# A change to a kernel

A Trainium2 kernel in Tile. Each change is traced through the code before it is run; then its result is given, and at the end why.

## The inputs

From the reference program:

~~~python
kernel_name = 'mk_conv_preact_d4_conv_nchw128_3cdb8c'
~~~

The reference program's inputs, by name, type and shape:

~~~text
x: float32 [2, 128, 56, 56]
L0_conv_w_qkv: float32 [384, 128]
L0_conv_w_proj: float32 [128, 128]
L0_conv_b_proj: float32 [128]
L0_conv_ln_g: float32 [128]
L0_conv_ln_b: float32 [128]
L1_conv_weight: float32 [128, 128, 3, 3]
L1_conv_bias: float32 [128]
L2_conv_router_w: float32 [512, 8]
L2_conv_w1: float32 [8, 512, 2048]
L2_conv_w2: float32 [8, 1024, 512]
L3_conv_f_in_w: float32 [512, 128]
L3_conv_f_conv_w: float32 [256, 4]
L3_conv_f_conv_b: float32 [256]
L3_conv_f_xproj_w: float32 [40, 256]
L3_conv_f_dt_w: float32 [256, 8]
L3_conv_f_dt_b: float32 [256]
L3_conv_f_Alog: float32 [256, 16]
L3_conv_f_D: float32 [256]
L3_conv_f_out_w: float32 [128, 256]
L3_conv_b_in_w: float32 [512, 128]
L3_conv_b_conv_w: float32 [256, 4]
L3_conv_b_conv_b: float32 [256]
L3_conv_b_xproj_w: float32 [40, 256]
L3_conv_b_dt_w: float32 [256, 8]
L3_conv_b_dt_b: float32 [256]
L3_conv_b_Alog: float32 [256, 16]
L3_conv_b_D: float32 [256]
L3_conv_b_out_w: float32 [128, 256]
L3_conv_fuse_w: float32 [128, 256]
L3_conv_ln_w: float32 [128]
L3_conv_ln_b: float32 [128]
~~~

## The kernel

This version passes the check below. Parts that the changes do not touch are left out, as marked.

~~~python
from contextlib import ExitStack
import concourse.bass as bass
import concourse.tile as tile
from concourse import mybir
from concourse.masks import make_identity
from concourse._compat import with_exitstack
F32 = mybir.dt.float32
AF = mybir.ActivationFunctionType
ALU = mybir.AluOpType
AX = mybir.AxisListType
PSUM = bass.MemoryType.PSUM
EXP_LN = "natural_log_exp_and_others"
P = 128
NB = 2
HW = 56
N = HW * HW
BLK = 448
NBLK = N // BLK
ROWS = BLK // HW
T = 112
NT = BLK // T
class Net:
    def __init__(self, ctx, tc, a):
        self.tc, self.nc, self.a = tc, tc.nc, a
        nc = self.nc
        self.const = ctx.enter_context(tc.tile_pool(name="const", bufs=1))
        self.small = ctx.enter_context(tc.tile_pool(name="small", bufs=3))
        self.x = self.const.tile([P, NB, N], F32, name="x")
        self.stats = [None] * NB
        xs = a["x"].rearrange("b c h w -> b c (h w)")
        half = 4 * BLK
        for b in range(NB):
            nc.sync.dma_start(self.x[:, b, :half], xs[b, :, :half])
            nc.scalar.dma_start(self.x[:, b, half:], xs[b, :, half:])
        self.ident = self.const.tile([P, P], F32, name="ident")
        make_identity(nc, self.ident)
        self.group = self.const.tile([P, P], F32, name="group")
        nc.gpsimd.memset(self.group, 0.25)
        g3 = self.group.rearrange("p (g k) -> p g k", k=4)
        nc.gpsimd.affine_select(
            out=g3, in_=g3, compare_op=ALU.is_ge, fill=0.0, base=0, pattern=[[-4, 32], [0, 4]], channel_multiplier=1
        )
        nc.gpsimd.affine_select(
            out=g3, in_=g3, compare_op=ALU.is_ge, fill=0.0, base=3, pattern=[[4, 32], [0, 4]], channel_multiplier=-1
        )
        self.eps = self.const.tile([P, 1], F32, name="eps")
        nc.gpsimd.memset(self.eps, 1e-5)
        self.ones = self.const.tile([1, T], F32, name="ones")
        nc.gpsimd.memset(self.ones, 1.0)
# ... lines 50 to 56 left out
        nc.scalar.activation(out, t, AF.Exp, scale=-0.5)
# ... lines 58 to 60 left out
    def column(self, name):
        v = self.a[name]
        n = v.shape[0] // P
        t = self.const.tile([P, n], F32, name=f"c_{name}")
        self.nc.gpsimd.dma_start(t, v.rearrange("(m p) -> p m", p=P))
        return t
    def xb(self, b, k):
        return self.x[:, b, k * BLK : (k + 1) * BLK]
    def take_stats(self, b, k):
        if k == 0:
            self.stats[b] = self.small.tile([P, NBLK, 6], F32, name=f"st{b}", tag=f"st{b}")
        self.nc.vector.bn_stats(self.stats[b][:, k, :], self.xb(b, k))
    def group_norm(self, b, pool, tag):
        nc, small = self.nc, self.small
        mv = small.tile([P, 2], F32, name="gn_mv", tag="gn_mv")
        nc.vector.bn_aggr(mv, self.stats[b].rearrange("p k s -> p (k s)"))
        ps = pool.tile([P, 512], F32, name="gn_ps", tag=tag)
        nc.tensor.matmul(ps[:, 0:1], self.group, mv[:, 0:1], start=True, stop=True)
        mean = small.tile([P, 1], F32, name="gn_mean", tag="gn_mean")
        nc.vector.tensor_copy(mean, ps[:, 0:1])
        d = small.tile([P, 1], F32, name="gn_d", tag="gn_d")
        nc.vector.tensor_sub(d, mv[:, 0:1], mean)
        q = small.tile([P, 1], F32, name="gn_q", tag="gn_q")
        nc.vector.scalar_tensor_tensor(q, d, d, mv[:, 1:2], ALU.mult, ALU.add)
        ps2 = pool.tile([P, 512], F32, name="gn_ps2", tag=tag)
        nc.tensor.matmul(ps2[:, 0:1], self.group, q, start=True, stop=True)
        rstd = small.tile([P, 1], F32, name="gn_rstd", tag="gn_rstd")
        self.inverse_root(rstd, ps2[:, 0:1])
        return mean, rstd
    def normed(self, out, in_, mean_rstd):
        self.nc.vector.tensor_scalar(out, in_, mean_rstd[0], mean_rstd[1], ALU.subtract, ALU.mult)
    def transposed(self, out, in_, pool, tag):
        k, m = in_.shape
        ps = pool.tile([P, 512], F32, name="tr_ps", tag=tag)
        self.nc.tensor.transpose(ps[:m, :k], in_, self.ident[:k, :k])
        self.nc.vector.tensor_copy(out, ps[:m, :k])
    def layer_norm_onto(self, y, gain, bias, x, work, pool, tag):
        nc, small = self.nc, self.small
        st = small.tile([T, NT, 6], F32, name="ln_st", tag="ln_st")
        mv = small.tile([T, NT, 2], F32, name="ln_mv", tag="ln_mv")
# ... lines 101 to 103 left out
        rstd = small.tile([T, NT], F32, name="ln_rstd", tag="ln_rstd")
        self.inverse_root(rstd, mv[:, :, 1])
        yn = work.tile([T, NT, P], F32, name="ln_yn", tag="ln_yn")
        for t in range(NT):
            nc.vector.tensor_scalar(
                yn[:, t, :], y[:, t, :], mv[:, t, 0:1], rstd[:, t : t + 1], ALU.subtract, ALU.mult
            )
        ps = pool.tile([P, 512], F32, name="ln_ps", tag=tag)
        for t in range(NT):
            nc.tensor.transpose(ps[:, t * T : (t + 1) * T], yn[:, t, :], self.ident[:T, :T])
# ... lines 114 to 127 stand in the diff
        w = one.tile([P, 3, P], F32, name="w_qkv")
        nc.gpsimd.dma_start(w, a["L0_conv_w_qkv"].rearrange("(s o) c -> o s c", o=P))
        wp = one.tile([P, P], F32, name="w_proj")
        nc.gpsimd.dma_start(wp, a["L0_conv_w_proj"])
        bp = one.tile([1, P], F32, name="b_proj")
        nc.gpsimd.dma_start(bp, a["L0_conv_b_proj"].rearrange("(o c) -> o c", o=1))
        ln_g, ln_b = net.column("L0_conv_ln_g"), net.column("L0_conv_ln_b")
        wk = one.tile([P, heads, 2, 64], F32, name="wk")
        nc.gpsimd.memset(wk, 0.0)
        wk_ps = ps.tile([P, 512], F32, name="wk_ps", tag="mm")
# ... lines 138 to 141 left out
        net.transposed(wv, w[:, 2, :], ps, "mm")
        wpt = one.tile([P, P], F32, name="wpt")
        net.transposed(wpt, wp, ps, "mm")
# ... lines 145 to 148 left out
        va = one.tile([P, len(tiles), heads, 2 * hd], F32, name="va")
        nc.gpsimd.memset(va[:, :, :, hd:], 1.0)
        for b in range(NB):
            for k in range(NBLK):
                net.take_stats(b, k)
        image, qs, ks, atts = {}, {}, {}, {}
        def normalized(b):
            xn = one.tile([P, N], F32, name=f"xn{b}", tag="xn")
            net.normed(xn, net.x[:, b, :], net.group_norm(b, ps, "mm"))
            image[b] = xn
        def queries(b):
            xn = image[b]
            sums = net.small.tile([P, side, side], F32, name="ag_sum", tag="ag_sum")
            nc.vector.tensor_reduce(
                sums, xn.rearrange("p (a r s q) -> p a s r q", a=side, r=8, s=side), AX.XY, ALU.add
# ... lines 164 to 168 left out
            g_ps = ps.tile([P, 512], F32, name="g_ps", tag="mm")
# ... lines 170 to 175 left out
            for p in range(2):
                t_ps = ps.tile([P, 512], F32, name="t_ps", tag="mm")
# ... lines 178 to 224 left out
        def keys(b, p):
            for h in (2 * p, 2 * p + 1):
                ks[b, h] = kq.tile([P, N], F32, name=f"k{b}{h}", tag="k", bufs=4)
                for k in range(NBLK):
                    k_ps = ps.tile([P, 512], F32, name="k_ps", tag="mm")
                    cols = slice(k * BLK, (k + 1) * BLK)
                    nc.tensor.matmul(
                        k_ps[:, :BLK],
                        wk[:, h].rearrange("c j d -> c (j d)"),
                        image[b][:, cols],
                        start=True,
                        stop=True,
                    )
                    nc.scalar.copy(ks[b, h][:, cols], k_ps[:, :BLK])
                r = 64 * (h % 2) + hd
                nc.gpsimd.memset(ks[b, h][r : r + 1, :], 1.0)
        def values(b):
            for i in range(0, len(tiles), 4):
                v_ps = ps.tile([P, 512], F32, name="v_ps", tag="mm")
                some = tiles[i : i + 4]
                for n, (m, size) in enumerate(some):
                    nc.tensor.matmul(
                        v_ps[:size, n * P : (n + 1) * P], image[b][:, m : m + size], wv, start=True, stop=True
                    )
                size = some[0][1]
                nc.vector.tensor_copy(
                    va[:size, i : i + len(some), :, :hd],
                    v_ps[:size, : len(some) * P].rearrange("t (n h d) -> t n h d", h=heads, d=hd),
                )
        def maxima(b, p, k):
            q = qs[b, p]
            nmx = net.small.tile([T, NT, 2], F32, name="nmx", tag="nmx")
            for t in range(NT):
                t0 = k * BLK + t * T
                part = net.small.tile([T, 2, NBLK], F32, name="mx_part", tag="mx_part")
                for m in range(NBLK):
# ... lines 261 to 271 left out
            row = ps.tile([P, 512], F32, name="row_ps", tag="mm")
# ... lines 273 to 279 left out
        def attend(b, p, k):
            q = qs[b, p]
            cols = slice(k * BLK, (k + 1) * BLK)
            if p == 0 and k == 0:
                atts[b] = work.tile([P, N], F32, name=f"att{b}", tag="att", bufs=1)
            av = ps.tile([P, 512], F32, name="av", tag="av")
            for i, (m, size) in enumerate(tiles):
                sc = sc_ps.tile([P, 2, 512], F32, name="sc_b", tag="sc")
                for j in range(2):
                    nc.tensor.matmul(
                        sc[:size, j, :BLK], ks[b, 2 * p + j][:, m : m + size], q[:, cols], start=True, stop=True
                    )
                ex = work.tile([P, 2, BLK], F32, name="ex", tag="ex", bufs=3)
                nc.scalar.activation(ex[:size], sc[:size, :, :BLK], AF.Exp)
                for j in range(2):
                    nc.tensor.matmul(
                        av[64 * j : 64 * j + 64, :BLK],
                        va[:size, i, 2 * p + j, :],
                        ex[:size, j, :],
                        start=i == 0,
                        stop=i == len(tiles) - 1,
                    )
            for j in range(2):
# ... lines 303 to 306 left out
                nc.vector.tensor_tensor(atts[b][r, cols], av[64 * j : 64 * j + hd, :BLK], rec[r, :], ALU.mult)
        def project(b, k):
            y = ps.tile([P, 512], F32, name="y_ps", tag="mm")
# ... lines 310 to 314 left out
            net.layer_norm_onto(y3, ln_g, ln_b, net.xb(b, k), work, ps, "mm")
            net.take_stats(b, k)
        blocks = [(b, p, k) for b in range(NB) for p in range(2) for k in range(NBLK)]
        for i in range(len(blocks) + 1):
            if i < len(blocks):
                b, p, k = blocks[i]
# ... lines 321 to 323 left out
                if k == 0:
                    keys(b, p)
                maxima(b, p, k)
            if i > 0:
                b, p, k = blocks[i - 1]
                if p == 0 and k == 0:
                    values(b)
# ... lines 331 to 337 stand in the diff
    na = heads * agents
    tiles = [(m, min(P, N - m)) for m in range(0, N, P)]
    STEPS = len(tiles)
    SUM = 5
    with ExitStack() as ctx:
        one = ctx.enter_context(tc.tile_pool(name="l0_one", bufs=1))
        work = ctx.enter_context(tc.tile_pool(name="l0_work", bufs=2))
        ps = ctx.enter_context(tc.tile_pool(name="l0_ps", bufs=3, space=PSUM))
        def bank(name):
            t = ps.tile([P, 2, 512], F32, name=name, tag="sc")
            return t[:, 0, :]
        class Banks:
            def tile(self, shape, dtype, name, tag):
                return bank(name)
        banks = Banks()
# ... lines 353 to 358 left out
        ln_g, ln_b = net.column("L0_conv_ln_g"), net.column("L0_conv_ln_b")
        wk = one.tile([P, P], F32, name="wk")
        net.transposed(wk, w[:, 1, :], banks, "mm")
        wv = one.tile([P, P], F32, name="wv")
        net.transposed(wv, w[:, 2, :], banks, "mm")
        wpt = one.tile([P, P], F32, name="wpt")
        net.transposed(wpt, wp, banks, "mm")
        full = one.tile([P, P], F32, name="full")
# ... lines 367 to 380 stand in the diff
            nc.gpsimd.memset(m.agbd, 0.0)
            m.agt = one.tile([2 * agents, 2, P], F32, name=f"agt{b}")
            m.g = one.tile([P, na], F32, name=f"g{b}")
            images.append(m)
        def stats(m, k):
            net.take_stats(m.b, k)
        def norm(m):
# ... lines 388 to 394 stand in the diff
        def agents_of(m):
            flat = m.agbd.rearrange("p h a -> p (h a)")
            for h in range(heads):
                rows = slice(h * hd, (h + 1) * hd)
                nc.vector.tensor_scalar_mul(
                    m.agbd[rows, h, :], m.sums.rearrange("p a s -> p (a s)")[rows, :], 1.0 / 64.0
                )
        def agent_products(m):
            g_ps = ps.tile([P, 2, 512], F32, name="g_ps", tag="sc")
            flat = m.agbd.rearrange("p h a -> p (h a)")
            nc.tensor.matmul(g_ps[:, 0, :na], w[:, 0, :], flat, start=True, stop=True)
            for p in range(2):
                pair = m.agbd[:, 2 * p : 2 * p + 2, :].rearrange("p h a -> p (h a)")
                nc.tensor.transpose(g_ps[: 2 * agents, 1, p * P : (p + 1) * P], pair, net.ident)
            def fetch():
                nc.scalar.copy(m.g, g_ps[:, 0, :na])
                nc.scalar.copy(m.agt.rearrange("c p d -> c (p d)"), g_ps[: 2 * agents, 1, : 2 * P])
            return fetch
        def keys(m, k):
            cols = slice(k * BLK, (k + 1) * BLK)
            k_ps = bank("k_ps")
            nc.tensor.matmul(k_ps[:, :BLK], wk, m.xn[:, cols], start=True, stop=True)
            return lambda: nc.scalar.copy(m.k[:, cols], k_ps[:, :BLK])
        def values(m, i):
            some = tiles[i : i + 4]
            v_ps = bank("v_ps")
            for n, (at, size) in enumerate(some):
                nc.tensor.matmul(
                    v_ps[:size, n * P : (n + 1) * P], m.xn[:, at : at + size], wv, start=True, stop=True
                )
            size = some[0][1]
            return lambda: nc.scalar.copy(
                m.va[:size, i : i + len(some), :],
                v_ps[:size, : len(some) * P].rearrange("t (n d) -> t n d", d=P),
            )
        class Block:
            def __init__(self, m, k):
                self.m, self.k = m, k
            def q_scores(self):
                m = self.m
                s_ps = ps.tile([P, 2, 512], F32, name="s_ps", tag="sc")
                for i in range(NT):
                    t0 = self.k * BLK + i * T
                    half, j = divmod(i, 2)
                    nc.tensor.matmul(
                        s_ps[:T, half, j * na : (j + 1) * na], m.xn[:, t0 : t0 + T], m.g, start=True, stop=True
# ... lines 441 to 443 left out
                return lambda: nc.scalar.activation(e2, s_ps[:T, :, : 2 * na], AF.Exp, scale=scale)
            def q_softmax(self):
# ... lines 446 to 452 left out
            def q_turn(self):
# ... lines 454 to 464 left out
            def q_mix(self):
# ... lines 466 to 470 left out
            def score(self, i):
# ... lines 472 to 474 left out
                ex = work.tile([P, heads, BLK], F32, name="ex", tag="ex", bufs=5)
# ... lines 476 to 490 left out
            def average(self, i):
# ... lines 492 to 503 left out
                if i == STEPS - 1:
                    def fetch():
                        self.att = work.tile([P, BLK], F32, name="att", tag="att")
                        nc.scalar.copy(self.att, self.av[:, :BLK])
# ... lines 508 to 526 left out
            def project(self):
                y_ps = bank("y_ps")
# ... lines 529 to 534 left out
            def measure(self):
                nc.vector.tensor_tensor(self.y, self.y, bp.unsqueeze(1).to_broadcast([T, NT, P]), ALU.add)
                st = net.small.tile([T, NT, 6], F32, name="ln_st", tag="ln_st")
                self.mv = net.small.tile([T, NT, 2], F32, name="ln_mv", tag="ln_mv")
# ... lines 539 to 542 left out
            def normalize(self):
                rstd = net.small.tile([T, NT], F32, name="ln_rstd", tag="ln_rstd")
                net.inverse_root(rstd, self.mv[:, :, 1])
                for t in range(NT):
                    nc.vector.tensor_scalar(
# ... lines 548 to 552 left out
                        ALU.mult,
                    )
            def turn_back(self):
                z_ps = bank("z_ps")
                for t in range(NT):
                    nc.tensor.transpose(z_ps[:, t * T : (t + 1) * T], self.y[:, t, :], net.ident[:T, :T])
                def fetch():
                    z = work.tile([P, BLK], F32, name="z", tag="z")
                    nc.scalar.activation(z, z_ps[:, :BLK], AF.Identity, bias=ln_b, scale=ln_g)
                    x = net.xb(self.m.b, self.k)
                    nc.gpsimd.tensor_add(x, x, z)
                return fetch
            def restat(self):
                net.take_stats(self.m.b, self.k)
        def do(stage):
# ... lines 568 to 587 stand in the diff
            6: "project",
            8: "measure",
            10: "normalize",
            13: "turn_back",
            16: "restat",
        }
        ahead = {9: "q_scores", 11: "q_softmax", 15: "q_turn", 18: "q_mix"}
        rest = opening(images[1])
        E = mybir.EngineType
        with tc.manual_schedule(engines={E.PE, E.Activation, E.DVE}):
            nc.scalar.preload_act_table_set(EXP_LN)
# ... lines 599 to 604 stand in the diff
                    fetches = []
                    blk.score(i)
                    waiting.append((blk, i))
                    quota = 0 if i == 1 else 2 if i == 3 else 1
                    if n == 0 and i == 0:
                        quota = 0
                    for _ in range(quota):
                        if len(waiting) > 1:
                            who, at = waiting.pop(0)
                            fetches.append(who.average(at))
                    if i == 2 and prev:
                        prev.sum_up(STEPS // SUM - 1)
                    if i >= SUM + 2 and (i - 2) % SUM == 0:
                        blk.sum_up((i - 2) // SUM - 1)
                    stage = None
                    if i in after and prev:
                        stage = getattr(prev, after[i])
                    elif i in ahead and n + 1 < len(blocks):
                        stage = getattr(blocks[n + 1], ahead[i])
                    elif rest and i > 2:
                        stage = rest.pop(0)
                    if stage:
# ... lines 627 to 632 stand in the diff
            prev.sum_up(STEPS // SUM - 1)
# ... lines 634 to 641 stand in the diff
            aflat = asum.rearrange("t b k h -> t (b k h)")
            for n, (v, op, cmp, limit) in enumerate(
                (
                    (ends[:, 0].rearrange("p b k -> p (b k)"), ALU.max, ALU.is_gt, 1e20),
# ... lines 646 to 651 left out
                nc.vector.tensor_reduce(worst[:size, n : n + 1], v, AX.X, op)
                nc.vector.tensor_single_scalar(bad[:size, n : n + 1], worst[:size, n : n + 1], limit, cmp)
            total = net.small.tile([P, 1], F32, name="bad_sum", tag="bad_sum")
            nc.vector.tensor_reduce(total, bad, AX.X, ALU.add)
# ... lines 656 to 691 stand in the diff
    def __init__(self, net, keep):
        self.net, self.keep = net, keep
        self.experts, self.hidden = 8, 1024
        self.half = HW // 2
        self.tok = self.half * self.half
        self.toks = NB * self.tok
        self.nt = self.toks // T
# ... lines 699 to 705 stand in the diff
        I32 = mybir.dt.int32
        keep = self.keep
        self.xd = dram.tile([toks, 512], F32, name="xd")
        self.os = dram.tile([TILES * SLOTS, 512], F32, name="os")
        with tc.tile_pool(name="l2_route", bufs=1) as one, tc.tile_pool(
            name="l2_route_ps", bufs=2, space=PSUM
        ) as ps:
            rw = one.tile([P, 4, experts], F32, name="rw")
            nc.gpsimd.dma_start(rw, a["L2_conv_router_w"].rearrange("(c q) e -> c q e", q=4))
            shape = [T, nt, experts]
            def wide(v):
                return v.unsqueeze(2).to_broadcast(shape)
            rank = one.tile([T, experts], F32, name="rank")
            for e in range(experts):
                nc.gpsimd.memset(rank[:, e : e + 1], float(experts - e))
            rank3 = rank.unsqueeze(1).to_broadcast(shape)
            before = one.tile([T, T], F32, name="before")
# ... lines 723 to 728 left out
            step = one.tile([P, experts, nt], F32, name="step")
            nc.gpsimd.memset(step, 1.0)
            nc.gpsimd.memset(step[:, :, 0:1], 0.0)
# ... lines 732 to 736 left out
                return t
            count_to = count("count_to", TILES)
            slot_of = count("slot_of", SLOTS, parts=T)
            token = count("token", nt, by=T, down=1, parts=T)
# ... lines 741 to 747 stand in the diff
                for q in range(4):
                    net.normed(
                        xq[:, q, b * tok : (b + 1) * tok].rearrange("c (h w) -> c h w", w=half), self.place(b, q), mr
                    )
                l_ps = ps.tile([P, 512], F32, name="l_ps", tag="tr")
                some = range(b * nt // NB, (b + 1) * nt // NB)
                for n, t in enumerate(some):
                    for q in range(4):
                        nc.tensor.matmul(
                            l_ps[:T, n * experts : (n + 1) * experts],
                            xq[:, q, t * T : (t + 1) * T],
# ... lines 759 to 762 left out
                nc.vector.tensor_copy(
                    lg[:, some[0] : some[-1] + 1, :],
                    l_ps[:T, : len(some) * experts].rearrange("t (n e) -> t n e", e=experts),
                )
                for t in some:
                    tp = ps.tile([P, 512], F32, name="xt_ps", tag="tr")
                    for q in range(4):
                        nc.tensor.transpose(tp[:T, q * P : (q + 1) * P], xq[:, q, t * T : (t + 1) * T], net.ident)
# ... lines 771 to 776 left out
            nc.vector.tensor_tensor(pr, lg, wide(red), ALU.subtract)
            nc.scalar.activation(pr, pr, AF.Exp)
            sm = one.tile([T, nt], F32, name="sm")
            nc.vector.tensor_reduce(sm, pr, AX.X, ALU.add)
            nc.vector.reciprocal(sm, sm)
            nc.vector.tensor_tensor(pr, pr, wide(sm), ALU.mult)
            tops, hots = [], []
            for n in range(2):
# ... lines 785 to 787 left out
                nc.vector.tensor_tensor(hot, pr, wide(top), ALU.is_equal)
                nc.vector.tensor_tensor(hot, hot, rank3, ALU.mult)
                lead = one.tile([T, nt], F32, name=f"lead{n}")
                nc.vector.tensor_reduce(lead, hot, AX.X, ALU.max)
                nc.vector.tensor_tensor(hot, hot, wide(lead), ALU.is_equal)
# ... lines 793 to 809 left out
            nc.tensor.matmul(pre[:T, : nt * experts], before, flat, start=True, stop=True)
            by_e = one.tile([P, experts, nt], F32, name="by_e")
            nc.vector.tensor_copy(by_e, tot[:, : nt * experts].rearrange("p (n e) -> p e n", e=experts))
            upto = one.tile([P, experts, nt], F32, name="upto")
            nc.vector.tensor_tensor_scan(
                upto.rearrange("p e n -> p (e n)"),
                step.rearrange("p e n -> p (e n)"),
                by_e.rearrange("p e n -> p (e n)"),
                0.0,
                ALU.mult,
                ALU.add,
            )
            over = one.tile([P, experts, most], F32, name="over")
            nc.vector.tensor_tensor(
                over,
                upto[:, :, nt - 1 : nt].to_broadcast([P, experts, most]),
                floor.unsqueeze(1).to_broadcast([P, experts, most]),
                ALU.is_gt,
            )
            tiles = one.tile([P, experts], F32, name="tiles")
            nc.vector.tensor_reduce(tiles, over, AX.X, ALU.add)
            ends = one.tile([P, experts], F32, name="ends")
            nc.vector.tensor_tensor_scan(ends, every_e(net, one, experts), tiles, 0.0, ALU.mult, ALU.add)
            past = one.tile([P, TILES, experts], F32, name="past")
            nc.vector.tensor_tensor(
                past,
                ends.unsqueeze(1).to_broadcast([P, TILES, experts]),
                count_to.unsqueeze(2).to_broadcast([P, TILES, experts]),
# ... lines 838 to 840 left out
            nc.vector.tensor_reduce(whose, past, AX.X, ALU.add)
            self.whose = keep.tile([P, TILES], I32, name="whose_i")
            nc.vector.tensor_scalar_min(self.whose, whose, float(experts - 1))
            nc.vector.tensor_sub(upto, upto, by_e)
            start = one.tile([P, experts], F32, name="start")
            nc.vector.tensor_sub(start, ends, tiles)
            nc.vector.tensor_scalar_mul(start, start, float(SLOTS))
            slot = one.tile(shape, F32, name="slot")
            nc.vector.tensor_tensor(
                slot,
                pre[:T, : nt * experts].rearrange("t (n e) -> t n e", e=experts),
                upto[:T].rearrange("p e n -> p n e"),
                ALU.add,
            )
            nc.vector.tensor_tensor(slot, slot, start[:T].unsqueeze(1).to_broadcast(shape), ALU.add)
            total = one.tile([T, nt], F32, name="total")
            nc.vector.tensor_add(total, tops[0], tops[1])
# ... lines 858 to 864 stand in the diff
                nc.vector.tensor_tensor(hots[n], hots[n], slot, ALU.mult)
                at = one.tile([T, nt], F32, name=f"at{n}")
                nc.vector.tensor_reduce(at, hots[n], AX.X, ALU.add)
                at_i = keep.tile([T, nt], I32, name=f"at_i{n}")
                nc.vector.tensor_copy(at_i, at)
                self.slots.append(at_i)
# ... lines 871 to 876 left out
                nc.vector.scalar_tensor_tensor(low, tile_f, -float(SLOTS), at, ALU.mult, ALU.add)
# ... lines 878 to 890 left out
                nc.vector.tensor_tensor(
                    what[:, :, 1, :], what[:, :, 0, :], tops[n].unsqueeze(2).to_broadcast(by_tile), ALU.mult
                )
                nc.vector.tensor_tensor(
                    what[:, :, 0, :], what[:, :, 0, :], token.unsqueeze(2).to_broadcast(by_tile), ALU.mult
# ... lines 896 to 904 left out
            self.whom = keep.tile([P, TILES], I32, name="whom")
            nc.vector.tensor_copy(self.whom, inv[:, :TILES])
            self.share = keep.tile([P, TILES], F32, name="share")
# ... lines 908 to 917 left out
    def run(self, wpool, work, ps):
        net, nc, a = self.net, self.net.nc, self.net.a
        experts, hidden, toks = self.experts, self.hidden, self.toks
# ... lines 921 to 923 left out
        def weights(j):
            e = nc.sync.value_load(self.whose[0:1, j : j + 1], min_val=0, max_val=experts - 1)
            w1 = wpool.tile([P, 4, 2 * hidden], F32, name="w1", tag="w1")
            nc.sync.dma_start(w1, w1s[bass.ds(e, 1)].rearrange("o c q f -> (o c) q f"))
            w2 = wpool.tile([P, nj, 512], F32, name="w2", tag="w2")
# ... lines 929 to 970 left out
        for j in range(TILES):
            w1, w2 = weights(j)
# ... lines 973 to 977 left out
    def combine(self, b, gathered, bank):
        net, nc = self.net, self.net.nc
        half = self.half
        for k in range(self.nt // NB):
# ... lines 982 to 993 left out
            r0 = k * (T // half)
# ... lines 995 to 1006 left out
class MambaWeights:
    def __init__(self, net, one, nat, bank):
        nc, a = net.nc, net.a
        S, R, K = MAMBA_STATES, MAMBA_RANK, MAMBA_TAPS
# ... lines 1011 to 1014 left out
            def tile(self, shape, dtype, name, tag):
                return bank(name)
        ps = Banks()
# ... lines 1018 to 1022 left out
        for n, d in enumerate("fb"):
# ... lines 1024 to 1030 left out
            taps = nat.tile([P, 2, K], F32, name=f"{d}_conv", tag="nat_conv")
            nc.scalar.dma_start(taps, of("conv_w").rearrange("(m p) k -> p m k", p=P))
            w.conv = one.tile([P, 2, K, P], F32, name=f"{d}_conv_t")
# ... lines 1034 to 1081 left out
        for i in range(2):
            pad = one.tile([P, ROWS, HW + 2 * (K - 1)], F32, name=f"pad{i}")
            nc.gpsimd.memset(pad, 0.0)
            pads.append(pad)
def mamba_pair(net, out, wts, combine):
    tc, nc, a = net.tc, net.nc, net.a
    S, R, K = MAMBA_STATES, MAMBA_RANK, MAMBA_TAPS
# ... lines 1089 to 1101 left out
    with ExitStack() as ctx:
        work = ctx.enter_context(tc.tile_pool(name="l3_work", bufs=2))
        dram = ctx.enter_context(tc.tile_pool(name="l3_dram", bufs=3, space=bass.MemoryType.DRAM))
        ps = ctx.enter_context(tc.tile_pool(name="l3_ps", bufs=1, space=PSUM))
# ... lines 1106 to 1112 left out
        norms = {}
        def arrive(b):
            combine(b, gathered, wide_bank)
            mean, rstd = net.group_norm(b, ps, "mm")
            both_of = work.tile([P, 2], F32, name=f"norm{b}", tag=f"norm{b}", bufs=1)
            nc.vector.scalar_tensor_tensor(both_of[:, 0:1], mean, -1.0, rstd, ALU.mult, ALU.mult)
            nc.vector.tensor_copy(both_of[:, 1:2], rstd)
            norms[b] = (both_of[:, 1:2], both_of[:, 0:1])
        def mm(name):
            return ps.tile([P, 512], F32, name=name, tag="mm")
        class Block:
            def __init__(self, b, k):
                self.b, self.k = b, k
                self.ways = [Half(self, w) for w in ways]
            def norm(self):
                self.xn = pads[self.k % 2]
                scale, shift = norms[self.b]
                nc.scalar.activation(
                    self.xn[:, :, K - 1 : K - 1 + HW],
                    rows(net.xb(self.b, self.k)),
                    AF.Identity,
                    bias=shift,
                    scale=scale,
                )
            def fuse(self):
# ... lines 1138 to 1147 left out
                self.room = work.tile([P, 512], F32, name="ln_y", tag="ln_y", bufs=1)
# ... lines 1149 to 1162 left out
            def newton(self):
                t = net.small.tile([T, NT], F32, name="ln_t", tag="ln_t")
                v = net.small.tile([T, NT], F32, name="ln_v", tag="ln_v")
                self.shift = net.small.tile([T, NT], F32, name="ln_shift", tag="ln_shift")
# ... lines 1167 to 1173 left out
            def normalize(self):
                for t in range(NT):
                    nc.scalar.activation(
# ... lines 1177 to 1179 left out
                        bias=self.shift[:, t : t + 1],
                        scale=self.rstd[:, t : t + 1],
                    )
            def turn_back(self):
# ... lines 1184 to 1186 left out
                def fetch():
                    z = self.room[:, :BLK]
                    nc.scalar.activation(z, z_ps[:, :BLK], AF.Identity, bias=ln_b, scale=ln_w)
                    x = net.xb(self.b, self.k)
                    nc.gpsimd.tensor_add(x, x, z)
                    to = out.rearrange("b c h w -> b c (h w)")
                    nc.sync.dma_start(to[self.b, :, self.k * BLK : (self.k + 1) * BLK], x)
                return fetch
        class Half:
            def __init__(self, blk, w):
                self.blk, self.w = blk, w
                self.dA, self.dBu, self.hc = {}, {}, {}
            def conv(self, m):
# ... lines 1200 to 1246 left out
            def step(self, m):
# ... lines 1248 to 1252 left out
                bias = self.w.dt_b[:, m : m + 1]
                def fetch():
                    nc.scalar.activation(self.e[:, m, :], pm[:, :BLK], AF.Abs, bias=bias)
                    nc.scalar.activation(self.dt[:, m, :], pm[:, :BLK], AF.Relu, bias=bias)
# ... lines 1257 to 1286 left out
            def decay(self, u):
                j, m = self.unit(u)
                self.dA[u] = ps.tile([P, 1024], F32, name="dA", tag="dA", bufs=2)
                for r in range(2):
                    nc.scalar.activation(
# ... lines 1292 to 1294 left out
                        scale=self.w.A[:, j, 2 * m + r : 2 * m + r + 1],
# ... lines 1296 to 1348 left out
        blocks = [Block(b, k) for b in range(NB) for k in range(NBLK)]
        STEPS = 2 * UNITS
        agenda = {}
        def book(step, *stages):
            agenda.setdefault(step, []).extend(stages)
        for n, blk in enumerate(blocks):
            f, b = blk.ways
            at = STEPS * (n - 1)
            if n == 0:
# ... lines 1358 to 1364 left out
                for h, t in ((f, at + 18), (b, 2)):
                    for m in range(2):
                        book(t + m, lambda h=h, m=m: h.step(m))
                        book(t + 5 + (m if h is f else 2 * m), lambda h=h, m=m: h.softplus(m))
# ... lines 1369 to 1376 left out
            else:
                before = blocks[n - 1]
                book(at + 1, blk.norm)
                for i, (h, m) in enumerate(((f, 0), (f, 1), (b, 0), (b, 1))):
                    book(at + 4 + 2 * i, lambda h=h, m=m: h.conv(m))
# ... lines 1382 to 1386 left out
                for h, t in ((f, 18), (b, 26)):
                    for m in range(2):
                        book(at + t + m, lambda h=h, m=m: h.step(m))
# ... lines 1390 to 1403 left out
        book(STEPS * (len(blocks) - 1) + 14, lambda: silu(None, blocks[-1]))
        units = [(h, u) for blk in blocks for h in blk.ways for u in range(UNITS)]
        fetches, waiting = [], []
        def run(step):
            for stage in agenda.pop(step, []):
                f = stage()
                if f:
                    fetches.append(f)
        def fetch():
# ... lines 1413 to 1424 stand in the diff
                h.push(u)
            units[0][0].read_out(0)
            for n, (h, u) in enumerate(units):
# ... lines 1428 to 1430 left out
                fetch()
# ... lines 1432 to 1439 left out
                waiting.append((h, u))
# ... lines 1441 to 1447 left out
                run(n)
            fetch()
# ... lines 1450 to 1452 left out
            for step in sorted(agenda):
                run(step)
                fetch()
# ... lines 1456 to 1476 stand in the diff
    keep = ctx.enter_context(tc.tile_pool(name="keep", bufs=1))
    wide = keep.tile([1, 1], mybir.dt.int32, name="wide")
    layers(tc, a, out, wide, short_attention)
    with tc.If(tc.nc.values_load(wide[0:1, 0:1], min_val=0, max_val=1) > 0):
        layers(tc, a, out, wide, agent_attention)
# ... lines 1482 to 1501 left out
~~~

## The check

Each version is built for the chip and then run in the instruction-level simulator with its race detector on. The run must end, and the outputs must be finite and agree with the reference within bounds. A version can fail by a data race, a semaphore race, a deadlock, NaN or inf, wrong values, a read of memory that it has not written, or a refusal by the build. The simulator fills memory that was never written with NaN and refuses most reads of bytes that still belong to an earlier tile. Tile gives a tile its slot at its first write; tiles of one tag take their slots in the order in which the code first writes them, while other ready work may be reordered; a deadlock over slots is found when the kernel is built. The race detector takes semaphore waits and drains, with what follows from them, as order. Queue order serves between TensorE's matmuls and transposes, except in the row-tile case below; on another engine it does not order a compute instruction's write after an earlier compute instruction's read, whatever the distance. It also counts as data races, when nothing orders them, two engines on one PSUM bank and 32-partition quadrant, reads included; two matmuls from different row tiles of one tiling mode into one bank and quadrant; and two Pool instructions in which different Q7 cores both read or both write the same 16 partitions, the cores being counted from each operand's start partition. A wait on an engine's compute instruction covers its earlier compute instructions. Most reads of SBUF or PSUM bytes last written under another tensor's name are refused, padding included.

## Change 1, to the kernel above

~~~diff
--- before.py
+++ after.py
@@ -114,14 +114,14 @@
         z = work.tile([P, BLK], F32, name="ln_z", tag="ln_z")
         nc.scalar.activation(z, ps[:, :BLK], AF.Identity, bias=bias, scale=gain)
         nc.gpsimd.tensor_add(x, x, z)
-def agent_attention(net, wide=None):
+def agent_attention(net, wide=None, conv=None):
     tc, nc, a = net.tc, net.nc, net.a
     heads, hd, agents, side = 4, 32, 49, 7
     scale = hd**-0.5
     tiles = [(m, min(P, N - m)) for m in range(0, N, P)]
     with ExitStack() as ctx:
         one = ctx.enter_context(tc.tile_pool(name="l0_one", bufs=1))
-        kq = ctx.enter_context(tc.tile_pool(name="l0_kq", bufs=3))
+        kq = ctx.enter_context(tc.tile_pool(name="l0_kq", bufs=2))
         work = ctx.enter_context(tc.tile_pool(name="l0_work", bufs=2))
         sc_ps = ctx.enter_context(tc.tile_pool(name="l0_sc", bufs=2, space=PSUM))
         ps = ctx.enter_context(tc.tile_pool(name="l0_ps", bufs=2, space=PSUM))
@@ -331,7 +331,8 @@
                 attend(b, p, k)
                 if p == 1:
                     project(b, k)
-def short_attention(net, wide):
+    return []
+def short_attention(net, wide, conv):
     tc, nc, a = net.tc, net.nc, net.a
     heads, hd, agents, side = 4, 32, 49, 7
     scale = hd**-0.5
@@ -367,14 +368,15 @@
         nc.gpsimd.memset(full, 1.0)
         ends = one.tile([P, 2, NB, NBLK], F32, name="ends")
         asum = one.tile([T, NB, NBLK, 4 * heads], F32, name="asum")
+        conv.load(one.tile([P, N], F32, name="cw", tag="k1")[:, : 9 * P], banks)
         class Image:
             pass
         images = []
         for b in range(NB):
             m = Image()
             m.b = b
-            m.xn = one.tile([P, N], F32, name=f"xn{b}")
-            m.k = one.tile([P, N], F32, name=f"k{b}")
+            m.xn = one.tile([P, PAD * PAD], F32, name=f"xn{b}", tag=f"xn{b}")[:, :N]
+            m.k = one.tile([P, N], F32, name=f"k{b}", tag=f"k{b}")
             m.va = one.tile([P, len(tiles), P], F32, name=f"va{b}")
             m.sums = one.tile([P, side, side], F32, name=f"ag_sum{b}")
             m.agbd = one.tile([P, heads, agents], F32, name=f"agbd{b}")
@@ -388,7 +390,13 @@
             m.norm = net.group_norm(m.b, banks, "mm")
         def spread(m, k):
             cols = slice(k * BLK, (k + 1) * BLK)
-            net.normed(m.xn[:, cols], net.xb(m.b, k), m.norm)
+            if m is images[0]:
+                if k == 0:
+                    m.shift = net.small.tile([P, 1], F32, name="xn_shift", tag="xn_shift")
+                    nc.vector.scalar_tensor_tensor(m.shift, m.norm[0], -1.0, m.norm[1], ALU.mult, ALU.mult)
+                nc.scalar.activation(m.xn[:, cols], net.xb(m.b, k), AF.Identity, bias=m.shift, scale=m.norm[1])
+            else:
+                net.normed(m.xn[:, cols], net.xb(m.b, k), m.norm)
             nc.vector.tensor_reduce(
                 m.sums[:, k, :], m.xn[:, cols].rearrange("p (r s q) -> p s r q", r=8, s=side), AX.XY, ALU.add
             )
@@ -568,20 +576,22 @@
             fetch = stage()
             if fetch:
                 fetch()
+        blocks = [Block(m, k) for m in images for k in range(NBLK)]
         def opening(m):
             todo = [lambda k=k: stats(m, k) for k in range(NBLK)]
             todo.append(lambda: norm(m))
-            todo += [lambda k=k: spread(m, k) for k in range(NBLK)]
-            todo.append(lambda: agents_of(m))
-            todo.append(lambda: agent_products(m))
-            todo += [lambda k=k: keys(m, k) for k in range(NBLK)]
+            for k in range(NBLK):
+                todo += [lambda k=k: spread(m, k), lambda k=k: keys(m, k)]
+            todo += [lambda: agents_of(m), lambda: agent_products(m)]
+            if m is images[0]:
+                todo.append(blocks[0].q_scores)
             todo += [lambda i=i: values(m, i) for i in range(0, len(tiles), 4)]
+            if m is images[0]:
+                todo[-len(tiles) // 4 :] = []
+                rest = [lambda i=i: values(m, i) for i in range(0, len(tiles), 4)]
+                todo += [blocks[0].q_softmax, blocks[0].q_turn, blocks[0].q_mix] + rest
             return todo
-        blocks = [Block(m, k) for m in images for k in range(NBLK)]
         for stage in opening(images[0]):
-            do(stage)
-        first = blocks[0]
-        for stage in (first.q_scores, first.q_softmax, first.q_turn, first.q_mix):
             do(stage)
         after = {
             4: "divide",
@@ -599,6 +609,10 @@
             fetches, waiting = [], []
             prev = None
             for n, blk in enumerate(blocks):
+                if n == len(blocks) - 2:
+                    pad = one.tile([P, PAD * PAD], F32, name="pad0", tag="xn0")
+                    rest = [lambda: conv.norm(0, banks, "mm")]
+                    rest += [lambda k=k: conv.pad(0, pad, k) for k in range(NBLK)]
                 for i in range(STEPS):
                     for f in fetches:
                         f()
@@ -627,6 +641,7 @@
                         fetches.append(stage())
                     fetches = [f for f in fetches if f]
                 prev = blk
+            assert not rest
             while waiting:
                 who, at = waiting.pop(0)
                 fetches.append(who.average(at))
@@ -634,8 +649,14 @@
             for f in fetches:
                 if f:
                     f()
-            for i in sorted(after):
-                do(getattr(prev, after[i]))
+            tail = [getattr(prev, after[i]) for i in sorted(after)]
+            tail[4:4] = [None]
+            for k in range(NBLK):
+                if k < len(tail) and tail[k]:
+                    fetch = tail[k]()
+                conv.block(0, k, pad, bank("conv_ps"))
+                if k < len(tail) and tail[k] and fetch:
+                    fetch()
             bad = net.small.tile([P, 4], F32, name="bad", tag="bad")
             nc.vector.memset(bad, 0.0)
             worst = net.small.tile([P, 4], F32, name="worst", tag="worst")
@@ -656,36 +677,52 @@
             w_ps = bank("w_ps")
             nc.tensor.matmul(w_ps[0:1, 0:1], full[:, 0:1], total, start=True, stop=True)
             nc.vector.tensor_single_scalar(wide, w_ps[0:1, 0:1], 0.5, ALU.is_gt)
-def conv3x3(net, pool, ps):
-    nc, a = net.nc, net.a
-    w = pool.tile([P, P, 9], F32, name="cw", bufs=1)
-    nc.gpsimd.dma_start(w, a["L1_conv_weight"].rearrange("f c i j -> f c (i j)"))
-    bias = net.column("L1_conv_bias")
-    wt = pool.tile([P, 9, P], F32, name="cwt", bufs=1)
-    for k in range(9):
-        net.transposed(wt[:, k, :], w[:, :, k], ps, "mm")
-    for b in range(NB):
-        pad = pool.tile([P, HW + 2, HW + 2], F32, name=f"pad{b}", tag="pad")
-        for edge in (pad[:, 0, :], pad[:, HW + 1, :], pad[:, 1 : HW + 1, 0], pad[:, 1 : HW + 1, HW + 1]):
+    return [0]
+PAD = HW + 2
+class Conv3x3:
+    def __init__(self, net, keep):
+        self.net = net
+        self.wt = keep.tile([P, 9, P], F32, name="cwt")
+        self.bias = net.column("L1_conv_bias")
+        self.norms = {}
+    def load(self, raw, ps):
+        net = self.net
+        w = raw.rearrange("f (c k) -> f c k", k=9)
+        net.nc.gpsimd.dma_start(w, net.a["L1_conv_weight"].rearrange("f c i j -> f c (i j)"))
+        for k in range(9):
+            net.transposed(self.wt[:, k, :], w[:, :, k], ps, "mm")
+    def norm(self, b, ps, tag):
+        self.norms[b] = self.net.group_norm(b, ps, tag)
+    def pad(self, b, pad, k):
+        nc = self.net.nc
+        p3 = pad.rearrange("c (h w) -> c h w", w=PAD)
+        r0 = 1 + k * ROWS
+        edges = [p3[:, r0 : r0 + ROWS, 0], p3[:, r0 : r0 + ROWS, PAD - 1]]
+        if k == 0:
+            edges.append(p3[:, 0, :])
+        if k == NBLK - 1:
+            edges.append(p3[:, PAD - 1, :])
+        for edge in edges:
             nc.gpsimd.memset(edge, 0.0)
-        net.normed(
-            pad[:, 1 : HW + 1, 1 : HW + 1],
-            net.x[:, b, :].rearrange("c (h w) -> c h w", w=HW),
-            net.group_norm(b, ps, "mm"),
+        self.net.normed(
+            p3[:, r0 : r0 + ROWS, 1 : PAD - 1],
+            self.net.xb(b, k).rearrange("c (h w) -> c h w", w=HW),
+            self.norms[b],
         )
-        for k in range(NBLK):
-            acc = ps.tile([P, 512], F32, name="conv_ps", tag="conv", bufs=4)
-            for n in range(9):
-                i, j = divmod(n, 3)
-                nc.tensor.matmul(
-                    acc[:, :BLK].rearrange("f (r w) -> f r w", w=HW),
-                    wt[:, n, :],
-                    pad[:, k * ROWS + i : k * ROWS + i + ROWS, j : j + HW],
-                    start=n == 0,
-                    stop=n == 8,
-                )
-            nc.vector.scalar_tensor_tensor(net.xb(b, k), acc[:, :BLK], bias, net.xb(b, k), ALU.add, ALU.add)
-            net.take_stats(b, k)
+    def block(self, b, k, pad, acc):
+        net, nc = self.net, self.net.nc
+        p3 = pad.rearrange("c (h w) -> c h w", w=PAD)
+        for n in range(9):
+            i, j = divmod(n, 3)
+            nc.tensor.matmul(
+                acc[:, :BLK].rearrange("f (r w) -> f r w", w=HW),
+                self.wt[:, n, :],
+                p3[:, k * ROWS + i : k * ROWS + i + ROWS, j : j + HW],
+                start=n == 0,
+                stop=n == 8,
+            )
+        nc.vector.scalar_tensor_tensor(net.xb(b, k), acc[:, :BLK], self.bias, net.xb(b, k), ALU.add, ALU.add)
+        net.take_stats(b, k)
 SLOTS = 128
 TILES = 32
 class PatchExperts:
@@ -699,7 +736,7 @@
     def place(self, b, q):
         v = self.net.x[:, b, :].rearrange("c (h p w r) -> c p r h w", p=2, r=2, w=self.half)
         return v[:, q // 2, q % 2]
-    def route(self, dram):
+    def route(self, dram, wpool):
         net, nc, a = self.net, self.net.nc, self.net.a
         tc = net.tc
         experts, half, tok, toks, nt = self.experts, self.half, self.tok, self.toks, self.nt
@@ -741,7 +778,7 @@
             most = -(-toks // SLOTS)
             floor = one.tile([P, most], F32, name="floor")
             nc.gpsimd.tensor_scalar(floor, count_to[:, :most], float(SLOTS), 0.0, ALU.mult, ALU.add)
-            xq = one.tile([P, 4, toks], F32, name="xq", tag="room")
+            xq = wpool.tile([P, 4, 2 * self.hidden], F32, name="xq", tag="w1")
             lg = one.tile(shape, F32, name="lg")
             for b in range(NB):
                 mr = net.group_norm(b, ps, "tr")
@@ -858,7 +895,7 @@
             nc.vector.reciprocal(total, total)
             self.slots = []
             inv = ps.tile([P, 512], F32, name="inv", tag="tr")
-            room = one.tile([P, 4 * toks], F32, name="room", tag="room")
+            room = wpool.tile([P, self.hidden // P, 512], F32, name="room", tag="w2").rearrange("p j d -> p (j d)")
             is_slot = room[:T, : nt * SLOTS].rearrange("t (n s) -> t n s", s=SLOTS)
             what = room[:T, nt * SLOTS : nt * (SLOTS + 2 * TILES)].rearrange("t (n h j) -> t n h j", h=2, j=TILES)
             for n in range(2):
@@ -1413,12 +1450,14 @@
             for f in fetches:
                 f()
             fetches.clear()
-        arrive(0)
-        for step in sorted(s for s in agenda if s < 0):
-            run(step)
-            fetch()
-        arrive(1)
         E = mybir.EngineType
+        with tc.manual_schedule(engines={E.Activation}):
+            nc.scalar.preload_act_table_set(EXP_LN)
+            arrive(0)
+            for step in sorted(s for s in agenda if s < 0):
+                run(step)
+                fetch()
+            arrive(1)
         with tc.manual_schedule(engines={E.PE, E.Activation, E.DVE, E.Pool, E.SP}):
             units[0][0].decay(0)
             for h, u in units[:2]:
@@ -1456,21 +1495,32 @@
 def layers(tc, a, out, wide, attention):
     with ExitStack() as ctx:
         net = Net(ctx, tc, a)
-        attention(net, wide)
-        keep = ctx.enter_context(tc.tile_pool(name="l2_keep", bufs=1, side="right"))
-        dram = ctx.enter_context(tc.tile_pool(name="l2_dram", bufs=1, space=bass.MemoryType.DRAM))
-        experts = PatchExperts(net, keep)
-        with tc.tile_pool(name="l2_w", bufs=2) as wpool:
-            with tc.tile_pool(name="l1", bufs=2) as pool, tc.tile_pool(name="l1_ps", bufs=2, space=PSUM) as ps:
-                conv3x3(net, pool, ps)
-                experts.route(dram)
+        keep = ctx.enter_context(tc.tile_pool(name="keep2", bufs=1, side="right"))
+        with tc.tile_pool(name="l1_keep", bufs=1) as taps:
+            conv = Conv3x3(net, taps)
+            done = attention(net, wide, conv)
+            dram = ctx.enter_context(tc.tile_pool(name="l2_dram", bufs=1, space=bass.MemoryType.DRAM))
+            experts = PatchExperts(net, keep)
             one = ctx.enter_context(tc.tile_pool(name="l3_one", bufs=1, side="right"))
-            with tc.tile_pool(name="l2_work", bufs=2, reuse_waits="tile") as work, tc.tile_pool(
-                name="l2_ps", bufs=2, space=PSUM
-            ) as ps:
-                with tc.tile_pool(name="l3_setup", bufs=1) as nat:
-                    wts = MambaWeights(net, one, nat, lambda name: ps.tile([P, 512], F32, name=name, tag="h", bufs=4))
-                experts.run(wpool, work, ps)
+            with tc.tile_pool(name="l2_w", bufs=2) as wpool:
+                with tc.tile_pool(name="l1_ps", bufs=2, space=PSUM) as ps, tc.tile_pool(name="l1", bufs=2) as nat:
+                    if 0 not in done:
+                        conv.load(nat.tile([P, 9 * P], F32, name="cw"), ps)
+                    for b in range(NB):
+                        if b not in done:
+                            pad = wpool.tile([P, 4, 2048], F32, name=f"pad{b}", tag="w1").rearrange("p q f -> p (q f)")
+                            pad = pad[:, : PAD * PAD]
+                            conv.norm(b, ps, "mm")
+                            for k in range(NBLK):
+                                conv.pad(b, pad, k)
+                            for k in range(NBLK):
+                                conv.block(b, k, pad, ps.tile([P, 512], F32, name="conv_ps", tag="conv", bufs=4))
+                    experts.route(dram, wpool)
+                    wts = MambaWeights(net, one, nat, lambda name: ps.tile([P, 512], F32, name=name, tag="mm"))
+                with tc.tile_pool(name="l2_work", bufs=2, reuse_waits="tile") as work, tc.tile_pool(
+                    name="l2_ps", bufs=2, space=PSUM
+                ) as ps:
+                    experts.run(wpool, work, ps)
         mamba_pair(net, out, wts, experts.combine)
 @with_exitstack
 def network(ctx: ExitStack, tc: tile.TileContext, a: dict, out: bass.AP):
~~~

### Trace

1. The diff, in order.
 - `agent_attention` gains `conv` and returns `[]`; pool `l0_kq` goes from `bufs=3` to `bufs=2`.
 - `short_attention` loads conv taps through tag `k1`, widens `xn{b}` to 3364 columns, and moves image 0's spread to ScalarE.
 - `opening` interleaves spread with keys and moves image 0's first q stages ahead of its values.
 - At n = 12 a `pad0` tile takes tag `xn0`, with eight stages put in `rest`; the tail interleaves seven conv blocks through `bank("conv_ps")`.
 - `conv3x3` becomes `Conv3x3` with `load`, `norm`, `pad` and `block`.
 - `route` takes `xq` from tag `w1` and `room` from tag `w2`.
 - `mamba_pair` puts its opening under a manual schedule of Activation.
 - `layers` re-nests the pools and builds the Mamba weights after routing, from tag `mm`.

2. Tag `k1`. `conv.load(one.tile(... tag="k1")[:, : 9 * P], banks)` writes 1152 columns by DMA, and nine transposes read exactly those. Image 1's `m.k` is first written later, by `keys` in `rest`, so the slot's order is cw and then k1. `banks.tile(shape, dtype, name, tag)` matches the call in `transposed`. This closes.

3. Spread on ScalarE. `m.shift` = (mean · -1) · rstd, and Identity(rstd · x + shift) equals (x - mean) · rstd. The [P,1] bias and scale are legal per-partition operands. `m.norm` is set by the `norm` stage, which precedes every spread. Values and operands agree.

4. `opening(images[0])`. There are 25 tiles, so `-len(tiles) // 4` is -25 // 4 = -7, and `range(0, 25, 4)` has 7 entries. The deletion removes exactly the seven values stages, which are appended again after `q_mix`. The assignment to `rest` is local to `opening`. `blocks` is defined before the call, and its constructor only stores `m` and `k`. `q_scores` follows `agent_products`, which writes `m.g`. No stage is lost.

5. Is `rest` empty when it is replaced at n = 12? Image 1 has 7 + 1 + 14 + 2 + 7 = 31 stages. Block 0 has 22 steps above i = 2 less four `ahead` steps, so 18; blocks 1 to 12 have 12 each. Image 1 is therefore open during block 2, before `q_scores` of block 7 at n = 6. The 8 pad stages fit in n = 12's 12 free steps, so `assert not rest` holds.

6. `pad0` on `xn0`. The last reader of image 0's `xn` is `q_scores` of block 6, run at n = 5. The pad's rows 1 + 8k to 8 + 8k, columns 0 and 57, and rows 0 and 57 (k = 0 and k = 6) are memset; `normed` fills columns 1 to 56. All 58 × 58 cells have a writer under the name `pad0` before the conv reads them. Image 0's statistics were finished by the `restat` at n = 7. This closes.

7. The tail. `after` has keys 4, 6, 8, 10, 13 and 16, so `tail` with the inserted None has seven entries for k = 0..6. At k = 5 `turn_back` writes `z_ps`, the conv writes another of three slots, VectorE drains the conv and then `fetch` drains `z_ps`. Nothing in that order waits for a later line. `conv.block` overwrites `xb(0,k)` only after all seven pads have read x.

8. Routing space. `xq[:, q, :1568]` lies within 2048 columns. `room` has 8 · 512 = 4096 columns, and the printed uses end at 14 · (128 + 64) = 2688. PSUM holds `mm` 2 + `conv` 4 + `tr` 2 = 8 banks, as before. The size of `l3_one` is left out, so the SBUF sum cannot be formed; against it, the 25088-byte `room` and two 13456-byte pads have left their pools.

9. `arrive` under the manual schedule. The printed calls produce `norms[b]` before the stages that use it, and Activation simply follows code order. No printed line makes an earlier ScalarE instruction wait on a later one.

10. `l0_kq` at two buffers. Tag `k` carries its own `bufs=4`, so the default matters only to other tiles of the pool. The pool's name and `q = qs[b, p]` point to the query tiles. Their allocation falls in left-out lines. What is printed: `def queries(b)` takes no `p`, whereas `keys(b, p)` does, and it contains `for p in range(2):`. It therefore appears to produce both `qs[b,0]` and `qs[b,1]`.

11. Slots by hand. With three: q(0,0) in slot 0, q(0,1) in 1, q(1,0) in 2, and q(1,1) in slot 0, free after `attend(0,0,6)`. With two: q(1,0) takes the slot of q(0,0), also free by then; q(1,1) must wait for q(0,1). The readers of q(0,1) end with `attend(0,1,6)`.

12. Where does that reader stand? Blocks are numbered 0 to 27. At i = 14 the block is (1,0,0): the opening of image 1 comes in the three left-out lines before `if k == 0: keys(b, p)`, then `keys(1,0)` and `maxima(1,0,0)`. Only then does `b, p, k = blocks[i - 1]` give `attend(0,1,6)`. The write of q(1,1) therefore precedes in code the last reader whose release it needs.

13. Can reordering save it? `attend(0,1,6)` needs `av` and `sc` slots. Tag `mm` has two slots. If the seven blocks of q(1,1) come from `mm` banks, their evacuations wait on the blocked slot and both `mm` slots fill. `keys(1,0)` with `tag="mm"` then cannot first write `k_ps`, and `maxima(1,0,0)` has no keys. If `maxima` takes its scores from `sc_ps`, its tiles precede those of `attend(0,1,6)` in tag `sc`, so the attend waits for maxima. The cycle is q(1,1) → attend(0,1,6) → maxima(1,0,0) → keys(1,0) → `mm` → q(1,1).

14. How far is this printed? The `sc` allocation of `maxima` and the source of q lie in left-out lines. PSUM is fully used: `sc` 2 × 2 banks, `mm` 2, `av` 2. The name `sc_b` in `attend` suggests a sibling on the same tag. If `maxima` used neither tag in this way, this cycle would not form.

15. Other nesting. `keep2` and `l3_one` are both on the right, and `l3_one` opens after `keep2`. `taps` stays open through the second image's conv, so `conv.wt` is live for b = 1. In the agent path `done` is `[]`, `conv.load` runs in `nat`, and both pads come from `w1`. These close.

16. Weighing. The short path closes on values, coverage and slots. Its riskiest new access is `pad0`, closed by the edge list in `pad` and by the last `q_scores` of image 0 at n = 5. The strongest fault is the cut of `l0_kq` to two while the next image's two queries are produced one block ahead of the last reader of the old pair. That yields a slot cycle which the build finds even though the path stands under `tc.If`. Second is lack of SBUF space, which cannot be summed. The forecast is a deadlock, qualified by the left-out allocation lines.

Verdict before the run: it deadlocks (chance of passing: 35 in 100).

### Result

The version deadlocked.

~~~text
DeadlockException: Deadlock detected!
Tile q11_23252 (needed by I-23295, InstActivation from kernel.py::224) is waiting for a slot of tag 'q' of pool 'l0_kq' (bufs=2); all of that tag's slots are held by q01_18311, q10_23251.
Tile s_ps_23341 (needed by I-23342, InstMatmult from kernel.py::194) is waiting for a slot of tag 'mm' of pool 'l0_ps' (bufs=2); all of that tag's slots are held by q_ps_23293, q_ps_23336.
If the tiles on a line above must be live at the same time, raise bufs= for their tag or give some of them another tag.
  line 1548, in kernel: with _tile.TileContext(nc) as tc:
~~~

## Trying a fix

Steps 11 to 13 found it: `q11_23252` waits while q01 and q10 hold both `l0_kq` slots, and two `q_ps` tiles hold `mm`. A repair must place `attend(0,1,6)` before image 1's queries; unlike a third 12544-byte buffer, that costs no SBUF.

~~~diff
--- before.py
+++ after.py
@@ -317,4 +317,9 @@
         blocks = [(b, p, k) for b in range(NB) for p in range(2) for k in range(NBLK)]
         for i in range(len(blocks) + 1):
+            early = 0 < i < len(blocks) and blocks[i][1:] == (0, 0)
+            if early:
+                b, p, k = blocks[i - 1]
+                attend(b, p, k)
+                project(b, k)
             if i < len(blocks):
                 b, p, k = blocks[i]
@@ -325,5 +330,5 @@
                     keys(b, p)
                 maxima(b, p, k)
-            if i > 0:
+            if i > 0 and not early:
                 b, p, k = blocks[i - 1]
                 if p == 0 and k == 0:
~~~

At i = 14 the last readers of q(0,1) now precede image 1's opening, which likely stands in lines 321 to 323, so two slots serve both pairs. Block 13 has p = 1 and needs no `values`; it is not attended twice. No space is added. A second fault in the shortened path or the re-nested pools may still show once the build ends, which is the main risk. Chance of passing: 70 in 100.

The patched version passed the check.

The run confirms that `l0_kq` at two slots builds and passes once `attend(0,1,6)` and `project(0,6)` come before image 1's queries; the patched version was not run on a chip. The patch cures the fault and gives up the coded lead of image 1's opening over that last block. "A repair must place" is too strong: the message itself offers "raise bufs=", and a third slot closes the trace's count. Both the 12544 bytes and the opening's place rest on left-out lines; the first is not marked as a guess.

## Why change 1 failed

Tiles of one tag that must be live at the same time need as many slots, because a slot is freed only after the last use of its tile. The rule follows from the message's advice on `bufs`.

Before the change, the third slot protected these lines: image 1's first query tile took it, and the second took the slot of image 0's first tile, whose last reader stood earlier in the code. With two slots, the second had to wait for a reader coded after its own write.

Why that attend could not run ahead is not named by the message; the likely link is the `sc` or `mm` slots that earlier-coded work must take first.

On a chip. The build stops while the instructions are being ordered, so no program exists and nothing reaches a chip.

The trace in hindsight. The forecast was right. Steps 10 to 12 decided it, and they hold. Steps 10, 11 and 13 leaned on left-out lines for the query tiles' tag, their writer and the `mm` banks; the message settles the tag, its holders and the two `q_ps` tiles in `mm`. Step 13's link through `maxima` and tag `sc` stays unconfirmed: the message shows `s_ps` waiting for `mm`, a waiter that the trace did not name. The SBUF doubt in step 16 is settled: the patched version builds with the pools at the sizes that the change gave them, so they fit.

To carry over. When a pool's `bufs` is lowered, count, for each tag without a `bufs` of its own, the tiles still to be used when the next one is first written. Where they fill the slots, check that the last use that must free one is coded before that write or can run ahead of it.
